# A change to a kernel

A Trainium2 kernel in raw Bass. Each change is traced through the code before it is run; then its result is given, and at the end why.

## The inputs

From the reference program:

~~~python
kernel_name = 'mk_flamingo_gated_d1_seqx_r8_82ab09'
~~~

The reference program's inputs, by name, type and shape:

~~~text
x: float32 [8, 128, 256]
ctx_2048: float32 [8, 128, 256]
g_xattn: float32 [1]
g_ffn: float32 [1]
L0_xattn_Wq: float32 [128, 128]
L0_xattn_bq: float32 [128]
L0_xattn_Wk: float32 [128, 128]
L0_xattn_bk: float32 [128]
L0_xattn_Wv: float32 [128, 128]
L0_xattn_bv: float32 [128]
L0_xattn_Wo: float32 [128, 128]
L0_xattn_bo: float32 [128]
L0_ffn_w_router: float32 [256, 32]
L0_ffn_corr_bias: float32 [32]
L0_ffn_gate_w: float32 [32, 256, 176]
L0_ffn_up_w: float32 [32, 256, 176]
L0_ffn_down_w: float32 [32, 176, 256]
L0_ffn_sh_gate_w: float32 [256, 352]
L0_ffn_sh_up_w: float32 [256, 352]
L0_ffn_sh_down_w: float32 [352, 256]
~~~

## The kernel

This version passes the check below. Parts that the changes do not touch are left out, as marked.

~~~python
from contextlib import ExitStack
import concourse.bass as bass
from concourse import mybir
F32 = mybir.dt.float32
F16 = mybir.dt.float16
I32 = mybir.dt.int32
U32 = mybir.dt.uint32
ALU = mybir.AluOpType
ACT = mybir.ActivationFunctionType
AXX = mybir.AxisListType.X
B, C, T = 8, 128, 256
NH, KC = 16, 8
NG, NJ = 4, 4
NE, M = 32, 176
MH = M // 2
KT = T // 128
GROUPS, TOPG, TOPK = 8, 4, 6
SCALE = float(KC) ** -0.5
# ... lines 19 to 25 stand in the diff
N = B * C
# ... lines 27 to 33 stand in the diff
WW = KT * 2 * 2 * M
WD = 2 * 2 * T
WX = WW + WD
TABLE_STEPS = 12
# ... lines 38 to 44 stand in the diff
         "B5", "NMT", "LG", "QS", "B6", "B7"]
POOL_TURNS = ["values", "weights0", "split", "context", "weights1", "weights2", "row", "weights3", "send0", "send1",
              "xT", "send2"]
# ... lines 48 to 54 left out
def build(nc, x, ctx_in, g_xattn, g_ffn, Wq, bq, Wk, bk, Wv, bv, Wo, bo, w_router, corr_bias,
          gate_w, up_w, down_w, sh_gate_w, sh_up_w, sh_down_w, out):
    with ExitStack() as stack:
        def sb(name, shape, dt=F32):
            return stack.enter_context(nc.sbuf_tensor(name, shape, dt))
        def sem(name):
            return stack.enter_context(nc.semaphore(name))
        ident = sb("ident", [128, 128])
        zeros = sb("zeros", [128, 128])
        ones = sb("ones", [128, NE])
# ... lines 65 to 71 left out
        tg = sb("tg", [128, 2])
        wr = sb("wr", [128, KT, NE])
        corr = sb("corr", [128, NE])
        xs = sb("xs", [128, B, T])
# ... lines 76 to 82 left out
        ctxb = sb("ctxb", [128, B + 1, T])
# ... lines 84 to 91 left out
        wide = sb("wide", [128, (2 * 2 * NJ * NG * T) // 2 + NP * NG * T])
# ... lines 93 to 96 left out
        vM = sb("vM", [128, 2, KT, NJ, 128])
        nmx = sb("nmx", [128, KT, NJ, NG, 32])
        Pb = wide[:, 2 * half_wide:].rearrange("p (n g t) -> p n g t", n=NP, g=NG)
        ring_w = wide[:, 0:WR * WX // 2].bitcast(F16)
        rD = sb("rD", [128, T])
        on = sb("on", [128, T])
# ... lines 103 to 108 left out
        s1 = sb("s1", [128, 1])
        xc = sb("xc", [128, T])
        xn2 = sb("xn2", [128, T])
# ... lines 112 to 118 stand in the diff
        tri16 = sb("tri16", [128, 128], F16)
# ... lines 120 to 131 stand in the diff
        filling = sb("filling", [128, PAY])
        tb = sb("tb", [128, 4, NE])
        over = sb("over", [128, NE, 8])
        cols = sb("cols", [128, 9])
        delta = sb("delta", [128, 2, NE])
        row_of = sb("row_of", [1, 128], I32)
        expert_of = sb("expert_of", [1, 128], I32)
# ... lines 139 to 146 stand in the diff
        sg = sb("sg", [128, 2, M])
# ... lines 148 to 154 stand in the diff
        bxT = sb("bxT", [128, 2, 2, KT, 128], F16)
        bsg = sb("bsg", [128, 2, M])
        bh = sb("bh", [128, 2, M])
# ... lines 158 to 166 stand in the diff
            return ps[:, 2 * s:2 * s + 2, :].rearrange("p a b -> p (a b)")
        def od(par):
            return ps[:, 6 + par, :]
# ... lines 170 to 176 left out
        pool_setup = sem("pool_setup")
        pool_zeroed = sem("pool_zeroed")
        setup_done = sem("setup_done")
# ... lines 180 to 202 left out
        rt_step = sem("rt_step")
        w_in = [sem(f"w_in{i}") for i in range(RAW)]
# ... lines 205 to 214 left out
        y_done = sem("y_done")
        acc_done = sem("acc_done")
        fin_done = sem("fin_done")
# ... lines 218 to 225 stand in the diff
        table_filled = sem("table_filled")
        table_ready = sem("table_ready")
        bx_in = [sem(f"bx_in{j}") for j in range(WB)]
# ... lines 229 to 231 left out
        bid_done = sem("bid_done")
# ... lines 233 to 235 left out
        bsilu_done = sem("bsilu_done")
        bh_done = sem("bh_done")
        bhT_filled = sem("bhT_filled")
# ... lines 239 to 251 stand in the diff
        block = stack.enter_context(nc.Block())
        def wait_filled(eng, job, n):
            eng.wait_ge(filled[slot(job)], use(job, n) + 1)
        def wait_emptied(eng, job, n):
            eng.wait_ge(emptied[slot(job)], use(job, n) + 1)
        def link(eng, semaphore, base, count):
            done = [0]
            def step(instruction):
                done[0] += 1
                assert done[0] <= count
                instruction.then_inc(semaphore, 1)
                eng.wait_ge(semaphore, base + done[0])
            return step
# ... lines 265 to 274 left out
        def blocks(eng, step, begin=lambda b, count: None):
            def steps(start, b, count):
                given = begin(b, count)
                for u in range(count):
                    step(b + u, (start + u) % WB, u, given)
            first = 2 * WB - 1
            rounds = (NB - (WB - 1) - first) // WB
            steps(0, 0, first)
            with eng.Fori(0, rounds) as t:
                steps(first, t * WB + first, WB)
            steps(first, first + WB * rounds, NB + 2 - first - WB * rounds)
        def entries(engine, row, b, count, top):
            return nc.values_load_multi_w_load_instructions(
                row[0:1, bass.ds(b, count)], engines=[engine], min_val=0, max_val=top,
                skip_runtime_bounds_check_because="the tables' entries are bounded by how they are made")[1]
        def since(b, k):
            return not isinstance(b, int) or b >= k
# ... lines 292 to 302 left out
        def _(sp):
            for i, w in enumerate((Wq, Wk, Wv, Wo)):
                sp.dma_start(wnat[:, i, :], w).then_inc(consts_in, 16)
            for i, v in enumerate((bq, bk, bv, bo)):
                sp.dma_start(bias[:, i:i + 1], v.rearrange("(p a) -> p a", a=1)).then_inc(consts_in, 16)
            sp.dma_start(ctxb[:, 0:B, :], ctx_in.rearrange("b p t -> p b t")).then_inc(ctx_in_s, 16)
            for i, v in enumerate((g_xattn, g_ffn)):
                sp.dma_start(gates[:, i:i + 1], v.partition_broadcast(128)).then_inc(consts_in, 16)
            sp.dma_start(wr[:, :, :], w_router.rearrange("(k p) e -> p k e", p=128)).then_inc(consts_in, 16)
            sp.dma_start(corr[:, :], corr_bias.partition_broadcast(128)).then_inc(consts_in, 16)
            def load_expert(par, gate, up, down):
                sp.dma_start(wraw[:, par, :, 0, :], gate.rearrange("(k p) m -> p k m", p=128)).then_inc(w_in[par], 16)
                sp.dma_start(wraw[:, par, :, 1, :], up.rearrange("(k p) m -> p k m", p=128)).then_inc(w_in[par], 16)
# ... lines 316 to 325 stand in the diff
                for i in range(4):
                    r = n * 4 + i
                    sp.wait_ge(w_lo, r * 2 + 2)
                    if kind < B - 1:
                        load_expert(i, gate_w[r + RAW], up_w[r + RAW], down_w[r + RAW])
                    elif i < 2:
                        half = slice(i * M, (i + 1) * M)
                        load_expert(i, sh_gate_w[:, half], sh_up_w[:, half], sh_down_w[half, :])
                    if kind > 0 or i > 0:
                        sp.wait_ge(stored, r * 16)
                    sp.dma_start(PACK[r], pk[:, i % 2, :]).then_inc(stored, 16)
            periods(sp, period)
            sp.wait_ge(stored, 16 * NE)
            sp.wait_ge(p_used, 8 * B)
            def fetch_expert(e, u):
                sp.dma_start(ring_w[:, WX * u:WX * u + WX], PACK[e]).then_inc(experts_in, 16)
            for e in range(WR):
# ... lines 343 to 348 stand in the diff
                    last_block = sp.value_load(blocks_to[0:1, bass.ds(t * WR + u, 1)], min_val=1, max_val=NB + 1)
# ... lines 350 to 363 stand in the diff
            sp.wait_ge(out_done, 16 * (B // 2))
        @block.gpsimd
        def _(pool):
            pool.sem_inc(send_tick, 1)
            pool.wait_ge(memsets, 1)
            nc.gpsimd.affine_select(out=ident[:, :], in_=zeros[:, :], compare_op=ALU.not_equal, fill=1.0, base=0,
                                    pattern=[[-1, 128]], channel_multiplier=1).then_inc(pool_setup, 1)
            nc.gpsimd.affine_select(out=ob[:, 0:NG], in_=zeros[:, 0:NG], compare_op=ALU.not_equal, fill=1.0,
                                    base=-ROW, pattern=[[-32, NG]], channel_multiplier=1).then_inc(pool_setup, 1)
            nc.gpsimd.affine_select(out=tri[:, :], in_=zeros[:, :], compare_op=ALU.is_ge, fill=1.0, base=0,
                                    pattern=[[-1, 128]], channel_multiplier=1).then_inc(pool_setup, 1)
            nc.gpsimd.iota(counting[:, 0:NE + 1], pattern=[[CAP, NE + 1]], base=1, channel_multiplier=0)\
                .then_inc(pool_setup, 1)
            nc.gpsimd.iota(counting[:, NE + 1:2 * NE + 2], pattern=[[CAP, NE + 1]], base=0, channel_multiplier=1)\
# ... lines 378 to 385 stand in the diff
                nc.gpsimd.tensor_tensor(qkl[:, :, :], qk32[:, :, :], qkh[:, :, :], ALU.subtract).then_inc(split_lo, 1)
            def mask_v(par):
                for s in range(KT):
                    for J in range(NJ):
                        cols = slice(KC * J, KC * J + KC)
                        nc.gpsimd.tensor_tensor(
                            vM[:, par, s, J, :].rearrange("p (g c) -> p g c", c=32)[:, :, cols],
                            v32[:, s, :].rearrange("p (g c) -> p g c", c=32)[:, :, cols],
                            zeros[:, :].rearrange("p (g c) -> p g c", c=32)[:, :, cols], ALU.add).then_inc(v_masked, 1)
            def place_ctx(b):
                nc.gpsimd.tensor_tensor(ctxv[:, 0:128], ctxb[:, b, 0:128], zeros[:, :], ALU.add).then_inc(ctx_placed, 1)
                nc.gpsimd.tensor_tensor(ctxv[:, 128:T], ctxb[:, b, 128:T], zeros[:, :], ALU.add).then_inc(ctx_placed, 1)
            pool.wait_ge(ctx_in_s, 16)
            place_ctx(0)
            for tile in (vM[:, :, :, :, :], q2M[:, :, :, :, :]):
# ... lines 401 to 408 stand in the diff
            pool.wait_ge(proj0_filled, 1)
            place_ctx(1)
            def low_weights(r, i):
# ... lines 412 to 414 left out
                nc.gpsimd.tensor_tensor(W[:, par, :, 1, :], wraw[:, i, :, :, :].rearrange("p k a m -> p k (a m)"),
                                        W[:, par, :, 0, :], ALU.subtract).then_inc(w_lo, 1)
                nc.gpsimd.tensor_tensor(D[:, par, :, 1, :], draw[:, i, :, :], D[:, par, :, 0, :], ALU.subtract)\
                    .then_inc(w_lo, 1)
# ... lines 419 to 431 stand in the diff
            def send(c, par, ks=range(TOPK)):
                if ks[0] == 0:
# ... lines 434 to 436 left out
                    nc.gpsimd.tensor_tensor(tick[:, 0:1], zeros[:, 0:1], zeros[:, 0:1], ALU.add).then_inc(send_tick, 1)
                for k in ks:
                    nc.gpsimd.indirect_dma_start(XS, bass.IndirectOffsetOnAxis(ap=place[:, par, k:k + 1], axis=0),
                                                 pay[:, par, :], None).then_inc(sent[par], 16)
            def period(kind, n):
                par = kind % 2
                for job in POOL_TURNS:
# ... lines 444 to 452 left out
                    elif job == "xT" and has(kind, "XT"):
                        c = n - 2
                        wait_emptied(pool, "XT", n)
                        nc.gpsimd.tensor_tensor(xT[:, c, :, 1, :], xT32[:, :, :], xT[:, c, :, 0, :], ALU.subtract)\
# ... lines 457 to 462 left out
                    elif job == "row" and has(kind, "WO"):
                        fill_row(n, par)
                    elif job[0:4] == "send" and has(kind, "RK"):
                        k = 2 * int(job[4])
# ... lines 467 to 491 stand in the diff
            act.wait_ge(consts_in, 16 * 12)
            act.activation(tg[:, :], gates[:, :], ACT.Tanh).then_inc(tanh_done, 1)
# ... lines 494 to 496 left out
            def evacuate_qkv(src, semaphore, each):
# ... lines 498 to 501 left out
                act.activation(v32[:, :, :], src[:, 512:768].rearrange("p (a b) -> p a b", a=KT), ACT.Copy)\
# ... lines 503 to 521 left out
            act.wait_ge(setup_done, 2)
# ... lines 523 to 528 left out
            def scale_weights(r, i, kind):
                act.wait_ge(w_in[i], (r - i) * (48 // RAW) + 48)
                act.activation(wraw[:, i, :, :, :], wraw[:, i, :, :, :], ACT.Copy, scale=WS).then_inc(w_scaled, 1)
                act.activation(draw[:, i, :, :], draw[:, i, :, :], ACT.Copy, scale=WS).then_inc(w_scaled, 1)
# ... lines 533 to 535 left out
                act.activation(D[:, i % 2, :, 0, :], draw[:, i, :, :], ACT.Copy).then_inc(d_hi, 1)
            def period(kind, n):
                par = kind % 2
                c = n - 2
                for job in TURNS:
# ... lines 541 to 575 left out
                    elif job == "LG":
                        wait_filled(act, job, n)
                        act.wait_ge(rt_step, ROUTE_STEPS * c)
                        act.activation(el[:, :], ring(job)[:, 0:NE], ACT.Exp, scale=-1.0).then_inc(emptied[slot(job)], 1)
            periods(act, period)
            def high(i, buf, fresh=False):
# ... lines 582 to 584 left out
                act.activation(hT[:, buf, 0, :, :], ps[0:MH, 2 + buf, 0:256].rearrange("p (c t) -> p c t", c=2),
                               ACT.Copy).then_inc(hT_hi, 1)
            for i in range(2 * B):
                buf = i % 2
# ... lines 589 to 591 left out
                act.activation(sg[:, buf, :], ps[:, buf, 0:M], ACT.Silu, scale=1.0 / WS).then_inc(silu_done, 1)
                if i >= 1:
                    high(i - 1, 1 - buf, i < 3)
# ... lines 595 to 601 stand in the diff
            def fetch(b, j, row):
                if since(b, WB):
                    act.wait_ge(bid_done, b - WB + 1)
                act.dma_start(bx[:, j, :], XS[bass.ds(row, 128)]).then_inc(bx_in[j], 16)
            def keep_xT(b, buf):
                if not until(b):
                    return
                loads = act.value_load(loads_of[0:1, bass.ds(b, 1)], min_val=16, max_val=16 * NE)
                act.wait_ge(experts_in, loads)
                act.wait_ge(bxT_filled, b + 1)
                if since(b, 2):
                    act.wait_ge(bgu_done, b - 1)
                act.activation(bxT[:, buf, :, :, :],
# ... lines 615 to 621 stand in the diff
                if until(b):
                    act.wait_ge(bgu_done, b + 1)
                    if isinstance(b, int) and b >= 2:
                        act.wait_ge(bh_done, b - 1)
                    act.activation(bsg[:, buf, :], ps[:, buf, 0:M], ACT.Silu, scale=1.0 / WS).then_inc(bsilu_done, 1)
                if until(b + WB - 1):
                    fetch(b + WB - 1, (j + WB - 1) % WB, rows[u])
                if since(b, 1) and until(b - 1):
                    act.wait_ge(bhT_filled, b)
                    if since(b, 3):
# ... lines 632 to 643 stand in the diff
            blocks(act, step, begin)
        @block.tensor
        def _(pe):
# ... lines 647 to 651 left out
            pe.wait_ge(pool_setup, 1)
# ... lines 653 to 662 left out
            def stack_rows(dst, side, semaphore):
                for J in range(NJ):
                    cols = slice(T * J, T * J + T)
# ... lines 666 to 676 left out
            pe.wait_ge(setup_done, 2)
# ... lines 678 to 716 left out
            def rank(c, dst, semaphore):
                pe.wait_ge(rt_step, ROUTE_STEPS * (c + 1))
# ... lines 719 to 771 left out
            def gate_up(i, k, par, fresh):
                buf = k % 2
# ... lines 774 to 790 left out
            def down(i, buf, par, fresh):
                pe.wait_ge(hT_lo, i + 1)
                if not fresh:
                    pe.wait_ge(acc_done, i - 1 + B)
# ... lines 795 to 804 left out
            for i in range(2 * B + 2):
# ... lines 806 to 819 left out
                if i == TABLE_AT:
                    pe.wait_ge(tb_step, TABLE_STEPS)
# ... lines 822 to 825 left out
            def turn_x(b, j):
                if not until(b):
                    return
                buf = j % 2
                pe.wait_ge(bx_in[j], (b - j) * 4 + 16)
                for k in range(2 * KT):
                    part = slice(128 * k, 128 * k + 128)
# ... lines 833 to 837 left out
            def step(b, j, u, places):
                buf = j % 2
                place_2, place_0 = places[u], places[u + 2]
                turn_x(b + 1, (j + 1) % WB)
                if until(b):
                    pe.wait_ge(bxT_done, b + 1)
                    n = 0
                    for k in range(KT):
                        for a, w in ((0, 0), (0, 1), (1, 0)):
                            last = pe.matmul(ps[:, buf, 0:2 * M], bxT[:, buf, a, k, :],
                                             ring_w[:, bass.ds(place_0 + (2 * k + w) * 2 * M, 2 * M)],
                                             start=(n == 0), stop=(n == 5))
                            n += 1
                    last.then_inc(bgu_done, 1)
                if since(b, 1) and until(b - 1):
                    pe.wait_ge(bh_done, b)
                    for c in range(2):
                        last = pe.transpose(ps[0:MH, 3 - buf, 128 * c:128 * c + 128],
                                            bh[:, 1 - buf, MH * c:MH * c + MH], ident[:, :])
                    last.then_inc(bhT_filled, 1)
                if since(b, 2) and until(b - 2):
                    pe.wait_ge(bhT_done, b - 1)
                    n = 0
                    for c in range(2):
                        for a, w in ((0, 0), (0, 1), (1, 0)):
                            last = pe.matmul(ps[:, 4 + buf, 0:T], bhT[:, buf, a, c, :],
                                             ring_w[0:MH, bass.ds(place_2 + (WW + (2 * c + w) * T), T)],
                                             start=(n == 0), stop=(n == 5))
                            n += 1
                    last.then_inc(by_filled, 1)
            pe.wait_ge(acc_done, 3 * B)
# ... lines 869 to 873 left out
        def _(dve):
            dve.memset(zeros[:, :], 0.0).then_inc(memsets, 1)
            for tile in (nmx[:, :, :, :, :], pick[:, :, :, :, :, :], onesM[:, :, :]):
                dve.memset(tile, 0.0).then_inc(memsets, 1)
            dve.memset(filling[:, :], 0.0).then_inc(memsets, 1)
            dve.memset(ctxb[:, B, :], 0.0).then_inc(memsets, 1)
            dve.memset(ones[:, :], 1.0).then_inc(memsets, 1)
            dve.memset(ones16[:, :], 1.0).then_inc(memsets, 1)
            dve.memset(pk[64:128, :, WW:WX], 0.0).then_inc(memsets, 1)
# ... lines 883 to 885 left out
            dve.memset(delta[:, 0, 0:NE - 1], float(WX)).then_inc(memsets, 1)
            by_slot = delta[:, 0, :].rearrange("p (a b) -> p a b", b=WR)
            dve.wait_ge(memsets, 12)
            dve.memset(by_slot[:, 0:NE // WR - 1, WR - 1], -float(WX * (WR - 1))).then_inc(memsets, 1)
            dve.memset(delta[:, 1, 0:NE - 1], 1.0).then_inc(memsets, 1)
            dve.memset(emsum[:, :], 0.0).then_inc(dp_step, 1)
# ... lines 892 to 903 stand in the diff
                for r in rows:
                    for J in range(NJ):
                        dve.tensor_copy(pick[:, which, J, :, r, :], by_group[:, J, :, :])
            dve.tensor_reduce(onesrow[:, :], ob[:, 0:NG], AXX, ALU.max).then_inc(setup_done, 1)
            dve.wait_ge(setup_done, 2)
            dve.wait_ge(x_in, 16)
            for b in range(B):
                dve.bn_stats(st[:, b, :], xs[:, b, :]).then_inc(ln1, 1)
# ... lines 912 to 937 left out
            for k in range(B):
                dve.memset(acc[:, k, :], 0.0).then_inc(acc_done, 1)
# ... lines 940 to 949 left out
            def stack_maxima(n, par, kind):
# ... lines 951 to 953 left out
                dve.tensor_tensor(q2S[:, :, :], ring("NMT").rearrange("p (j t) -> p j t", j=NJ), qS[:, par, :, :],
                                  ALU.add).then_inc(emptied[slot("NMT")], 1)
# ... lines 956 to 969 left out
            def residual(n):
# ... lines 971 to 976 left out
                step(dve.scalar_tensor_tensor(out=xs[:, c, :], in0=wo_t[:, :], scalar=1.0, in1=xs[:, c, :],
                                              op0=ALU.mult, op1=ALU.add, accum_out=st2[:, 0:1]))
                step(dve.tensor_scalar(mv2[:, 0:1], st2[:, 0:1], 1.0 / T, None, ALU.mult))
                step(dve.tensor_scalar(xc[:, :], xs[:, c, :], mv2[:, 0:1], None, ALU.subtract))
                step(dve.scalar_tensor_tensor(out=wo_t[:, :], in0=xc[:, :], scalar=1.0, in1=xc[:, :], op0=ALU.mult,
                                              op1=ALU.mult, accum_out=st2[:, 1:2]))
                step(dve.tensor_scalar(ve2[:, :], st2[:, 1:2], 1.0 / T, EPS, ALU.mult, ALU.add))
            def norm_x1(n, kind):
                c = n - 2
                if kind > 2:
                    wait_filled(dve, "XT", n - 1)
                dve.wait_ge(pay_step, 3 * c)
                step = link(dve, rs_step, (RSQRT_STEPS + 1) * c, RSQRT_STEPS + 1)
# ... lines 990 to 996 stand in the diff
                q = row(2).rearrange("p (g q) -> p g q", q=NQ)
                pair = q.rearrange("p g (a b) -> p g a b", b=2)
                hi, lo = row(3, 16), row(4, 16)
                hv, lv = hi.rearrange("p (g a) -> p g a", a=2), lo.rearrange("p (g a) -> p g a", a=2)
                def best(values, width, count, r):
                    dve.tensor_copy(row(r + 1, 8), values[:, 0:8])
                    step(dve.max(row(r, 8), values))
                    kth = row(r, 8)[:, count - 1:count]
                    step(dve.tensor_scalar(row(r + 1, width), values, kth, None, ALU.is_gt))
                    step(dve.tensor_reduce(row(r + 2, 1), row(r + 1, width), AXX, ALU.add))
                    step(dve.tensor_scalar(row(r + 3, width), values, kth, None, ALU.is_equal))
                    step(dve.tensor_tensor_scan(row(r + 4, width), ones[:, 0:width], row(r + 3, width), row(r + 2, 1),
# ... lines 1009 to 1019 left out
                elif part == 1:
                    step(dve.tensor_tensor(row(5, 8), hv[:, :, 0], hv[:, :, 1], ALU.max))
                    step(dve.tensor_tensor(row(6, 8), hv[:, :, 0], hv[:, :, 1], ALU.min))
                    step(dve.tensor_tensor(row(7, 8), lv[:, :, 0], lv[:, :, 1], ALU.max))
                    step(dve.tensor_tensor(row(8, 8), row(6, 8), row(7, 8), ALU.max))
                    step(dve.tensor_tensor(row(9, 8), row(5, 8), row(8, 8), ALU.add))
                    gm = best(row(9, 8), 8, TOPG, 10)
                    gmb = gm.unsqueeze(2).to_broadcast([128, GROUPS, NQ])
                    step(dve.tensor_tensor(row(16).rearrange("p (g q) -> p g q", q=NQ), q, gmb, ALU.mult))
                    step(dve.tensor_scalar(row(9, 8), gm, -1.0, 3.0e38, ALU.add, ALU.mult))
                    step(dve.tensor_tensor(row(17).rearrange("p (g q) -> p g q", q=NQ),
                                           row(16).rearrange("p (g q) -> p g q", q=NQ),
                                           row(9, 8).unsqueeze(2).to_broadcast([128, GROUPS, NQ]), ALU.add))
# ... lines 1033 to 1040 stand in the diff
                step(dve.tensor_tensor(dp[:, 1, :], dp[:, 0, :], em16[:, :], ALU.mult))
                dve.tensor_copy(dp[:, 2, 8:16], dp[:, 1, 0:8])
                step(dve.max(dp[:, 2, 0:8], dp[:, 1, :]))
                step(dve.tensor_scalar(place[:, par, :], dp[:, 2, 0:TOPK], -1.0, None, ALU.add))
                step(dve.tensor_tensor(emsum[:, :], emsum[:, :], em16[:, :], ALU.add))
            def high_weights(r, i, kind):
# ... lines 1047 to 1050 left out
                dve.tensor_copy(W[:, par, :, 0, :], wraw[:, i, :, :, :].rearrange("p k a m -> p k (a m)"))\
# ... lines 1052 to 1094 left out
            def low(i, buf):
                dve.wait_ge(hT_hi, i + 1)
                dve.tensor_tensor(hT[:, buf, 1, :, :], ps[0:MH, 2 + buf, 0:256].rearrange("p (c t) -> p c t", c=2),
                                  hT[:, buf, 0, :, :], ALU.subtract).then_inc(hT_lo, 1)
            def add(i):
                k = i % B
                dve.wait_ge(y_done, i + 1)
                dve.wait_ge(acc_done, i + 1)
                dve.scalar_tensor_tensor(out=acc[:, k, :], in0=ps[:, 4 + i % 2, 0:T], scalar=1.0 / WS, in1=acc[:, k, :],
                                         op0=ALU.mult, op1=ALU.add).then_inc(acc_done, 1)
            def make_table():
                dve.wait_ge(counts_filled, 1)
                n_e = od(1)[:, 0:NE]
                step = link(dve, tb_step, 0, TABLE_STEPS)
                step(dve.tensor_tensor(pad_place[:, 0:NE], n_e, pad_row[:, 0:NE], ALU.add))
                step(dve.tensor_tensor(over[:, :, :], n_e.unsqueeze(2).to_broadcast([128, NE, 8]), full, ALU.is_gt))
                step(dve.tensor_reduce(tb[:, 0, :], over[:, :, :], AXX, ALU.add))
                step(dve.tensor_tensor_scan(tb[:, 1, :], ones[:, 0:NE], tb[:, 0, :], zeros[:, 0:1], ALU.mult, ALU.add))
                b = number[:, 0:1]
                step(dve.scalar_tensor_tensor(out=tb[:, 2, :], in0=tb[:, 1, :], scalar=b, in1=ones[:, 0:NE],
                                              op0=ALU.is_le, op1=ALU.mult, accum_out=cols[:, 0:1]))
                step(dve.scalar_tensor_tensor(out=tb[:, 3, :], in0=tb[:, 1, :], scalar=b, in1=tb[:, 0, :],
                                              op0=ALU.is_le, op1=ALU.mult, accum_out=cols[:, 1:2]))
                step(dve.tensor_tensor(cols[:, 2:3], b, cols[:, 1:2], ALU.subtract))
# ... lines 1119 to 1130 stand in the diff
                    if i >= 2:
                        dve.wait_ge(hT_filled, i - 1)
                    dve.scalar_tensor_tensor(out=h[:, i % 2, :], in0=ps[:, i % 2, M:2 * M], scalar=1.0 / WS,
                                             in1=sg[:, i % 2, :], op0=ALU.mult, op1=ALU.mult).then_inc(h_done, 1)
                if 1 <= i <= 2 * B:
                    low(i - 1, (i - 1) % 2)
                if i >= 3:
                    add(i - 3)
                if i == RANK_AT:
                    dve.wait_ge(rank7_filled, 1)
                    dve.tensor_tensor(dp[:, 0, :], od(0)[:, 0:NE], first_row, ALU.add).then_inc(rank7_read, 1)
# ... lines 1142 to 1145 left out
                if i == TABLE_AT:
                    dve.wait_ge(table_filled, 1)
                    row, weights, expert = (od(0)[0:1, 128 * k:128 * k + 128] for k in range(3))
                    dve.tensor_scalar(loads_of[:, :], expert, 1.0, 16.0, ALU.add, ALU.mult)
                    dve.tensor_copy(row_of[:, :], row)
                    dve.tensor_copy(place_of[:, 2:130], weights)
                    dve.tensor_copy(expert_of[:, :], expert).then_inc(table_ready, 1)
            for b in range(B):
                dve.wait_ge(acc_done, 2 * B + b + 1)
                dve.scalar_tensor_tensor(out=xs[:, b, :], in0=acc[:, b, :], scalar=tg[:, 1:2], in1=xs[:, b, :],
                                         op0=ALU.mult, op1=ALU.add).then_inc(fin_done, 1)
            def begin(b, count):
                return entries(mybir.EngineType.DVE, expert_of, b, count, NE - 1)
            def step(b, j, u, experts):
                buf = j % 2
# ... lines 1161 to 1171 stand in the diff
                                      bhT[:, 1 - buf, 0, :, :], ALU.subtract).then_inc(bhT_done, 1)
                if since(b, 2) and until(b - 2):
                    dve.wait_ge(by_filled, b)
                    dve.tensor_scalar(by[:, (j - 2) % WB, :], ps[:, 4 + buf, 0:T], 1.0 / WS, None, ALU.mult)\
# ... lines 1176 to 1189 stand in the diff
        "L0_xattn_Wv", "L0_xattn_bv", "L0_xattn_Wo", "L0_xattn_bo", "L0_ffn_w_router", "L0_ffn_corr_bias",
        "L0_ffn_gate_w", "L0_ffn_up_w", "L0_ffn_down_w", "L0_ffn_sh_gate_w", "L0_ffn_sh_up_w", "L0_ffn_sh_down_w"]
_OUT = (8, 128, 256)
# ... lines 1193 to 1205 left out
~~~

## The check

Each version is built for the chip and then run in the instruction-level simulator with its race detector on. The run must end, and the outputs must be finite and agree with the reference within bounds. A version can fail by a data race, a semaphore race, a deadlock, NaN or inf, wrong values, a read of memory that it has not written, or a refusal by the build. The simulator fills memory that was never written with NaN and refuses most reads of bytes that still belong to an earlier tile. The race detector takes semaphore waits and drains, with what follows from them, as order. Queue order serves between TensorE's matmuls and transposes, except in the row-tile case below; on another engine it does not order a compute instruction's write after an earlier compute instruction's read, whatever the distance. It also counts as data races, when nothing orders them, two engines on one PSUM bank and 32-partition quadrant, reads included; two matmuls from different row tiles of one tiling mode into one bank and quadrant; and two Pool instructions in which different Q7 cores both read or both write the same 16 partitions, the cores being counted from each operand's start partition. A wait on an engine's compute instruction covers its earlier compute instructions. Most reads of SBUF or PSUM bytes last written under another tensor's name are refused, padding included.

## Change 1, to the kernel above

~~~diff
--- before.py
+++ after.py
@@ -19,7 +19,7 @@
 EPS = 1e-5
 WS = 64.0
 ROW = 3 * KC
-ROUTE_STEPS = 29
+ROUTE_STEPS = 30
 RSQRT_STEPS = 11
 RSQRT_C = -2.0 ** 13
 DISPATCH_STEPS = 4
@@ -27,7 +27,9 @@
 CAP = N + 128
 SPARE = NE * CAP
 NB = (N * TOPK + NE * 127) // 128
-PAY = T + 1 + NE
+PAY = T + 2 * NE
+DUMP = TOPK * N
+SPARES = NB - N * TOPK // 128
 RAW = 4
 WB = 4
 WR = 8
@@ -38,7 +40,7 @@
 PACK_AT = ["PROJ", "B2", "A5", "B5"]
 RANK_AT, COUNT_AT, TABLE_AT = 0, 2, 5
 PADS_AT = 4
-POOL_PADS = NE - (2 * B - PADS_AT)
+SP_PADS = NE - (2 * B - PADS_AT)
 RING = 3
 NP = 4
 TURNS = ["A0", "A1", "A2", "WO", "PROJ", "B0", "A3", "B1", "A4", "B2", "XT", "A5", "B3", "KS", "A6", "B4", "A7", "RK",
@@ -112,7 +114,8 @@
         pay = sb("pay", [128, 2, PAY])
         pay16 = [pay[:, i, 0:T].bitcast(F16) for i in range(2)]
         xT32 = sb("xT32", [128, KT, 128])
-        xT = sb("xT", [128, B, KT, 2, 128], F16)
+        xT_room = sb("xT", [128, B * KT * 128])
+        xT = xT_room[:, :].bitcast(F16).rearrange("p (b k a t) -> p b k a t", b=B, k=KT, a=2)
         el = sb("el", [128, NE])
         rt = sb("rt", [128, 24, NE])
         tri = sb("tri", [128, 128])
@@ -120,12 +123,15 @@
         ones16 = sb("ones16", [128, 128], F16)
         em16 = sb("em16", [128, NE], F16)
         emsum = sb("emsum", [128, NE], F16)
-        counting = sb("counting", [128, 2 * (NE + 1) + (B + 1) + 8 * NE], I32)
-        counts = sb("counts", [128, 2 * (NE + 1) + (B + 1) + 8 * NE])
+        counting = sb("counting", [128, 2 * (NE + 1) + (B + 1) + 8 * NE + B + NE + SPARES], I32)
+        counts = sb("counts", [128, 2 * (NE + 1) + (B + 1) + 8 * NE + B + NE + SPARES])
         first_row = counts[:, 0:NE]
         pad_row = counts[:, NE + 1:2 * NE + 2]
         number = counts[:, 2 * NE + 2:2 * NE + 3 + B]
-        full = counts[:, 2 * NE + 3 + B:].rearrange("p (e k) -> p e k", k=8)
+        full = counts[:, 2 * NE + 3 + B:10 * NE + 3 + B].rearrange("p (e k) -> p e k", k=8)
+        first_slot = counts[:, 10 * NE + 3 + B:10 * NE + 3 + 2 * B]
+        dump_row = counts[:, 10 * NE + 3 + 2 * B:]
+        slot_base = sb("slot_base", [128, 2])
         dp = sb("dp", [128, 3, NE])
         place = sb("place", [128, 2, TOPK], U32)
         pad_place = sb("pad_place", [128, NE], U32)
@@ -139,8 +145,9 @@
         loads_of = sb("loads_of", [1, 128], I32)
         place_of = sb("place_of", [1, 2 + 128], I32)
         blocks_to = sb("blocks_to", [1, NE], I32)
-        wraw = sb("wraw", [128, RAW, KT, 2, M])
-        draw = sb("draw", [MH, RAW, 2, T])
+        raw = sb("raw", [128, RAW * (KT * 2 * M + 2 * T)])
+        wraw = raw[:, 0:RAW * KT * 2 * M].rearrange("p (i k a m) -> p i k a m", i=RAW, k=KT, a=2)
+        draw = raw[0:MH, RAW * KT * 2 * M:].rearrange("p (i c n) -> p i c n", i=RAW, c=2)
         pk = sb("pk", [128, 2, WX], F16)
         W = pk[:, :, 0:WW].rearrange("p b (k a m) -> p b k a m", k=KT, a=2)
         D = pk[0:MH, :, WW:WX].rearrange("p b (c a n) -> p b c a n", c=2, a=2)
@@ -148,7 +155,11 @@
         h = sb("h", [128, 2, M])
         hT = sb("hT", [MH, 2, 2, 2, 128], F16)
         acc = sb("acc", [128, B, T])
-        acc1 = vM[:, :, :, :, :].rearrange("p a b c d -> p (a b c d)").rearrange("p (b t) -> p b t", b=B)
+        six = TOPK * T
+        parts = [raw[:, six * i:six * (i + 1)] for i in range(3)]
+        parts += [acc[:, :, :].rearrange("p b t -> p (b t)")[:, 0:six],
+                  vM[:, :, :, :, :].rearrange("p a b c d -> p (a b c d)")[:, 0:six], xT_room[:, 0:six],
+                  wide[:, WR * WX // 2:WR * WX // 2 + six], ctxb[:, :, :].rearrange("p b t -> p (b t)")[:, 0:six]]
         bx = sb("bx", [128, WB, PAY])
         bid = sb("bid", [128, WB], U32)
         ident16 = sb("ident16", [128, 128], F16)
@@ -158,9 +169,9 @@
         bhT = sb("bhT", [MH, 2, 2, 2, 128], F16)
         by = sb("by", [128, WB, T])
         tick = sb("tick", [128, 2])
-        XS = nc.dram_tensor("rows_by_expert", (SPARE + 128, PAY), F32).ap()
+        XS = nc.dram_tensor("rows_by_expert", (SPARE + 128 * SPARES, PAY), F32).ap()
         PACK = nc.dram_tensor("split_weights", (NE, 128, WX), F16).ap()
-        SUM = [nc.dram_tensor(f"routed_sum{i}", (N + 128, T), F32).ap() for i in range(2)]
+        PICKED = nc.dram_tensor("picked_rows", (DUMP + 128 * (NE + SPARES), T), F32).ap()
         ps = stack.enter_context(nc.psum_tensor("ps", [128, 8, 512], F32))
         def ring(job):
             s = slot(job)
@@ -218,8 +229,8 @@
         dp_step = sem("dp_step")
         sent = [sem("sent0"), sem("sent1")]
         pads_sent = sem("pads_sent")
+        spares_in = sem("spares_in")
         more_pads_sent = sem("more_pads_sent")
-        zeroed = sem("zeroed")
         rank7_filled = sem("rank7_filled")
         counts_filled = sem("counts_filled")
         tb_step = sem("tb_step")
@@ -239,13 +250,12 @@
         bhT_done = sem("bhT_done")
         by_filled = sem("by_filled")
         by_done = sem("by_done")
-        added = [sem("added0"), sem("added1")]
-        odd_sum_in = sem("odd_sum_in")
-        even_sum_in = [sem("even_sum_in0"), sem("even_sum_in1")]
+        placed = [sem(f"placed{j}") for j in range(WB)]
+        part_in = [sem(f"part_in{b}") for b in range(B)]
         tail_sum = sem("tail_sum")
         pay_step = sem("pay_step")
         send_tick = sem("send_tick")
-        add_tick = sem("add_tick")
+        place_tick = sem("place_tick")
         rank7_read = sem("rank7_read")
         out_ready = sem("out_ready")
         out_done = sem("out_done")
@@ -316,10 +326,12 @@
                 sp.dma_start(draw[:, par, :, :], down.rearrange("(c p) n -> p c n", p=MH)).then_inc(w_in[par], 16)
             for e in range(RAW):
                 load_expert(e, gate_w[e], up_w[e], down_w[e])
-            sp.wait_ge(acc_done, B)
-            for total in SUM:
-                sp.dma_start(total[0:N].rearrange("(b p) t -> p b t", p=128), acc[:, :, :]).then_inc(zeroed, 16)
-            sp.dma_start(SUM[1][N:N + 128], acc[:, 0, :]).then_inc(zeroed, 16)
+            sp.wait_ge(setup_done, 2)
+            spare = XS[SPARE:SPARE + 128 * SPARES].rearrange("(i p) c -> p i c", p=128)
+            sp.dma_start(spare, filling[:, :].unsqueeze(1).to_broadcast([128, SPARES, PAY])).then_inc(spares_in, 16)
+            sp.wait_ge(spares_in, 16)
+            sp.dma_start(spare[:, :, PAY - 1:PAY], dump_row[:, NE:].unsqueeze(2),
+                         allow_slow_non_contiguous=True).then_inc(spares_in, 16)
             def period(kind, n):
                 if kind >= B:
                     return
@@ -343,6 +355,10 @@
                 if e >= 1:
                     sp.wait_ge(experts_in, 16 * e)
                 fetch_expert(e, e)
+            sp.wait_ge(tb_step, 1)
+            for e in range(0, SP_PADS, 4):
+                for i, row in enumerate(entries(mybir.EngineType.SP, pad_place, e, 4, SPARE)):
+                    sp.dma_start(XS[bass.ds(row, 128)], filling[:, :]).then_inc(pads_sent, 16)
             sp.wait_ge(table_ready, 1)
             with sp.Fori(0, NE // WR - 1) as t:
                 for u in range(WR):
@@ -350,14 +366,11 @@
                     sp.wait_ge(experts_in, t * (16 * WR) + 16 * (u + WR))
                     sp.wait_ge(by_filled, last_block)
                     fetch_expert(t * WR + (WR + u), u)
-            half = B // 2
-            sp.wait_ge(added[1], 16 * (NB // 2))
-            sp.dma_start(acc1[:, :, :], SUM[1][0:N].rearrange("(b p) t -> p b t", p=128)).then_inc(odd_sum_in, 16)
-            sp.wait_ge(added[0], 16 * ((NB + 1) // 2))
-            for i in range(2):
-                sp.dma_start(acc[:, half * i:half * i + half, :],
-                             SUM[0][128 * half * i:128 * half * (i + 1)].rearrange("(b p) t -> p b t", p=128))\
-                  .then_inc(even_sum_in[i], 16)
+            for j in range(WB):
+                sp.wait_ge(placed[j], 16 * ((NB - j + WB - 1) // WB))
+            for b in range(B):
+                sp.dma_start(parts[b], PICKED[TOPK * 128 * b:TOPK * 128 * (b + 1)].rearrange("(p k) t -> p (k t)", k=TOPK))\
+                  .then_inc(part_in[b], 16)
             for b in range(0, B, 2):
                 sp.wait_ge(out_ready, b + 2)
                 sp.dma_start(out[b:b + 2].rearrange("b p t -> p b t"), xs[:, b:b + 2, :]).then_inc(out_done, 16)
@@ -378,8 +391,12 @@
                 .then_inc(pool_setup, 1)
             nc.gpsimd.iota(counting[:, 2 * NE + 2:2 * NE + 3 + B], pattern=[[128, B + 1]], base=0, channel_multiplier=1)\
                 .then_inc(pool_setup, 1)
-            nc.gpsimd.iota(counting[:, 2 * NE + 3 + B:], pattern=[[0, NE], [128, 8]], base=0, channel_multiplier=0)\
-                .then_inc(pool_setup, 1)
+            nc.gpsimd.iota(counting[:, 2 * NE + 3 + B:10 * NE + 3 + B], pattern=[[0, NE], [128, 8]], base=0,
+                           channel_multiplier=0).then_inc(pool_setup, 1)
+            nc.gpsimd.iota(counting[:, 10 * NE + 3 + B:10 * NE + 3 + 2 * B], pattern=[[TOPK * 128, B]], base=-1,
+                           channel_multiplier=TOPK).then_inc(pool_setup, 1)
+            nc.gpsimd.iota(counting[:, 10 * NE + 3 + 2 * B:], pattern=[[128, NE + SPARES]], base=DUMP,
+                           channel_multiplier=1).then_inc(pool_setup, 1)
             nc.gpsimd.memset(kM[:, :, :, :, :], 0.0).then_inc(pool_zeroed, 1)
             def split_low(p):
                 pool.wait_ge(split_hi, p + 1)
@@ -401,8 +418,6 @@
                 nc.gpsimd.memset(tile, 0.0).then_inc(pool_zeroed, 1)
             pool.wait_ge(setup_done, 2)
             pool.wait_ge(pool_zeroed, 3)
-            nc.gpsimd.dma_start(XS[SPARE:SPARE + 128], filling[:, :]).then_inc(sent[0], 16)
-            nc.gpsimd.dma_start(SUM[0][N:N + 128, 0:T], filling[:, 0:T]).then_inc(sent[1], 16)
             pool.wait_ge(qkv0_ready, 3)
             split_low(0)
             mask_v(0)
@@ -419,13 +434,13 @@
             def fill_row(n, par):
                 c = n - 2
                 if not isinstance(n, int) or n > 3:
-                    pool.wait_ge(sent[par], (c - par) * (8 * TOPK) + 16)
+                    pool.wait_ge(sent[par], (c - par) * (8 * TOPK))
                 pool.wait_ge(rs_step, (RSQRT_STEPS + 1) * (c + 1))
                 no = zeros[:, :].unsqueeze(1).to_broadcast([128, KT, 128])
                 high, low = (pay16[par][:, T * i:T * i + T].rearrange("p (k t) -> p k t", k=KT) for i in range(2))
                 x = xn2[:, :].rearrange("p (k t) -> p k t", k=KT)
                 nc.gpsimd.tensor_tensor(high, x, no, ALU.add).then_inc(pay_step, 1)
-                nc.gpsimd.tensor_tensor(pay[:, par, T:T + 1], number[:, bass.ds(c, 1)], zeros[:, 0:1], ALU.add)\
+                nc.gpsimd.tensor_tensor(slot_base[:, par:par + 1], first_slot[:, bass.ds(c, 1)], zeros[:, 0:1], ALU.add)\
                     .then_inc(pay_step, 1)
                 pool.wait_ge(pay_step, 3 * c + 2)
                 nc.gpsimd.tensor_tensor(low, x, high, ALU.subtract).then_inc(pay_step, 1)
@@ -467,25 +482,16 @@
                         send(n - 3, 1 - par, range(k, k + 2))
             periods(pool, period)
             send(B - 1, (B - 1) % 2)
-            pool.wait_ge(tb_step, 1)
-            for e in range(POOL_PADS):
-                nc.gpsimd.indirect_dma_start(XS, bass.IndirectOffsetOnAxis(ap=pad_place[:, e:e + 1], axis=0),
-                                             filling[:, :], None).then_inc(pads_sent, 16)
-            def add_block(b, j, u, given):
+            def place_block(b, j, u, given):
                 if not until(b):
                     return
-                buf = j % 2
                 pool.wait_ge(by_done, b + 1)
                 pool.wait_ge(bid_done, b + 1)
-                if since(b, 2):
-                    pool.wait_ge(added[buf], (b - buf) * 8)
-                pool.wait_ge(add_tick, b)
-                nc.gpsimd.tensor_tensor(tick[:, 1:2], zeros[:, 0:1], zeros[:, 0:1], ALU.add).then_inc(add_tick, 1)
-                nc.gpsimd.indirect_dma_start(SUM[buf], bass.IndirectOffsetOnAxis(ap=bid[:, j:j + 1], axis=0),
-                                             by[:, j, :], None, compute_op=ALU.add).then_inc(added[buf], 16)
-            pool.wait_ge(zeroed, 16 * 3)
-            pool.wait_ge(sent[1], 16)
-            blocks(pool, add_block)
+                pool.wait_ge(place_tick, b)
+                nc.gpsimd.tensor_tensor(tick[:, 1:2], zeros[:, 0:1], zeros[:, 0:1], ALU.add).then_inc(place_tick, 1)
+                nc.gpsimd.indirect_dma_start(PICKED, bass.IndirectOffsetOnAxis(ap=bid[:, j:j + 1], axis=0),
+                                             by[:, j, :], None).then_inc(placed[j], 16)
+            blocks(pool, place_block)
         @block.scalar
         def _(act):
             act.dma_start(xs[:, :, :], x.rearrange("b p t -> p b t")).then_inc(x_in, 16)
@@ -595,7 +601,7 @@
                 if i == PADS_AT:
                     act.wait_ge(tb_step, 1)
                 if i >= PADS_AT:
-                    e = POOL_PADS + i - PADS_AT
+                    e = SP_PADS + i - PADS_AT
                     row, = entries(mybir.EngineType.Activation, pad_place, e, 1, SPARE)
                     act.dma_start(XS[bass.ds(row, 128)], filling[:, :]).then_inc(more_pads_sent, 16)
             high(2 * B - 1, 1)
@@ -615,7 +621,7 @@
                                ps[:, 6 + buf, :].bitcast(F16)[:, 0:512].rearrange("p (a k t) -> p a k t", a=2, k=KT),
                                ACT.Copy).then_inc(bxT_done, 1)
             def begin(b, count):
-                return entries(mybir.EngineType.Activation, row_of, b + WB - 1, count, SPARE)
+                return entries(mybir.EngineType.Activation, row_of, b + WB - 1, count, SPARE + 128 * (SPARES - 1))
             def step(b, j, u, rows):
                 buf = j % 2
                 keep_xT(b + 1, 1 - buf)
@@ -632,12 +638,13 @@
                         act.wait_ge(by_filled, b - 1)
                     act.activation(bhT[:, 1 - buf, 0, :, :], ps[0:MH, 3 - buf, 0:256].rearrange("p (c t) -> p c t", c=2),
                                    ACT.Copy).then_inc(bhT_hi, 1)
-            for par in range(2):
-                act.wait_ge(sent[par], 16 * TOPK * B // 2 + 16)
-            act.wait_ge(pads_sent, 16 * POOL_PADS)
-            act.wait_ge(more_pads_sent, 16 * (NE - POOL_PADS))
+            act.wait_ge(sent[0], 16 * TOPK * B // 2)
+            act.wait_ge(sent[1], 16 * TOPK * B // 2)
+            act.wait_ge(pads_sent, 16 * SP_PADS)
+            act.wait_ge(spares_in, 32)
+            act.wait_ge(more_pads_sent, 16 * (NE - SP_PADS))
             act.wait_ge(table_ready, 1)
-            first_rows = entries(mybir.EngineType.Activation, row_of, 0, WB - 1, SPARE)
+            first_rows = entries(mybir.EngineType.Activation, row_of, 0, WB - 1, SPARE + 128 * (SPARES - 1))
             for b in range(WB - 1):
                 fetch(b, b, first_rows[b])
             keep_xT(0, 0)
@@ -892,12 +899,12 @@
             dve.wait_ge(memsets, 14)
             for J in range(NJ):
                 dve.memset(onesM[:, J, :].rearrange("p (g c) -> p g c", c=32)[:, :, KC * J:KC * J + KC], 1.0)
-            dve.wait_ge(pool_setup, 7)
+            dve.wait_ge(pool_setup, 9)
             dve.tensor_copy(tri16[:, :], tri[:, :])
             dve.tensor_copy(ident16[:, :], ident[:, :])
             dve.tensor_copy(counts[:, :], counting[:, :]).then_inc(setup_done, 1)
             dve.wait_ge(setup_done, 1)
-            dve.tensor_copy(filling[:, T:T + 1], number[:, B:B + 1])
+            dve.tensor_copy(filling[:, T + NE:PAY], dump_row[:, 0:NE])
             dve.memset(full[:, :, 0], -1.0)
             by_group = ident[:, :].rearrange("p (g j c) -> p j g c", g=NG, j=NJ)
             for which, rows in enumerate(((0, 1), (2,), (0, 2), (1,))):
@@ -990,7 +997,7 @@
                 inverse_root(step, ve2[:, :], (s0[:, :], s1[:, :]))
                 step(dve.tensor_scalar(xn2[:, :], xc[:, :], s0[:, 0:1], 1.0 / RSQRT_C, ALU.mult, ALU.mult))
             def route(part, c, par):
-                step = link(dve, rt_step, c * ROUTE_STEPS + (0, 5, 20)[part], (5, 15, 9)[part])
+                step = link(dve, rt_step, c * ROUTE_STEPS + (0, 5, 20)[part], (5, 15, 10)[part])
                 NQ = NE // GROUPS
                 def row(i, w=NE):
                     return rt[:, i, 0:w]
@@ -1033,8 +1040,10 @@
                 else:
                     em = best(row(17), NE, TOPK, 18)
                     dve.wait_ge(pay_step, 3 * c + 3)
-                    step(dve.scalar_tensor_tensor(out=pay[:, par, T + 1:PAY], in0=em, scalar=1.0 / WS, in1=row(1),
+                    step(dve.scalar_tensor_tensor(out=pay[:, par, T:T + NE], in0=em, scalar=1.0 / WS, in1=row(1),
                                                   op0=ALU.mult, op1=ALU.mult))
+                    step(dve.tensor_tensor_scan(pay[:, par, T + NE:PAY], ones[:, 0:NE], em, slot_base[:, par:par + 1],
+                                                ALU.mult, ALU.add))
                     step(dve.tensor_copy(em16[:, :], em))
             def dispatch(c, par):
                 step = link(dve, dp_step, DISPATCH_STEPS * c + 1, DISPATCH_STEPS)
@@ -1119,12 +1128,11 @@
                 step(dve.tensor_scalar(cols[:, 3:4], cols[:, 2:3], 128.0, None, ALU.mult))
                 step(dve.scalar_tensor_tensor(out=cols[:, 4:5], in0=cols[:, 0:1], scalar=float(CAP), in1=cols[:, 3:4],
                                               op0=ALU.mult, op1=ALU.add))
-                step(dve.tensor_scalar(cols[:, 6:7], cols[:, 4:5], float(SPARE), None, ALU.min))
+                step(dve.tensor_scalar(cols[:, 6:7], cols[:, 4:5], float(SPARE + 128 * (SPARES - 1)), None, ALU.min))
                 for k in range(2):
                     step(dve.scalar_tensor_tensor(out=tb[:, 2, :], in0=tb[:, 1, :], scalar=b, in1=delta[:, k, :],
                                                   op0=ALU.is_le, op1=ALU.mult, accum_out=cols[:, 7 + k:8 + k]))
                 dve.tensor_scalar(blocks_to[:, :], tb[0:1, 1, :], 1.0, None, ALU.add)
-            dve.wait_ge(zeroed, 16 * 3)
             for i in range(2 * B + 3):
                 if i < 2 * B:
                     dve.wait_ge(silu_done, i + 1)
@@ -1161,11 +1169,11 @@
                 if until(b):
                     dve.wait_ge(bsilu_done, b + 1)
                     dve.scalar_tensor_tensor(out=bh[:, buf, :], in0=ps[:, buf, M:2 * M],
-                                             scalar=bx[:, j, bass.ds(experts[u] + (T + 1), 1)], in1=bsg[:, buf, :],
+                                             scalar=bx[:, j, bass.ds(experts[u] + T, 1)], in1=bsg[:, buf, :],
                                              op0=ALU.mult, op1=ALU.mult).then_inc(bh_done, 1)
                     if since(b, WB):
-                        dve.wait_ge(added[buf], (b - buf) * 8 - 16)
-                    dve.tensor_copy(bid[:, j:j + 1], bx[:, j, T:T + 1]).then_inc(bid_done, 1)
+                        dve.wait_ge(placed[j], (b - j) * (16 // WB))
+                    dve.tensor_copy(bid[:, j:j + 1], bx[:, j, bass.ds(experts[u] + (T + NE), 1)]).then_inc(bid_done, 1)
                 if since(b, 1) and until(b - 1):
                     dve.wait_ge(bhT_hi, b)
                     dve.tensor_tensor(bhT[:, 1 - buf, 1, :, :], ps[0:MH, 3 - buf, 0:256].rearrange("p (c t) -> p c t", c=2),
@@ -1176,14 +1184,14 @@
                        .then_inc(by_done, 1)
             dve.wait_ge(fin_done, B)
             blocks(dve, step, begin)
-            dve.wait_ge(odd_sum_in, 16)
             for b in range(B):
-                dve.scalar_tensor_tensor(out=xs[:, b, :], in0=acc1[:, b, :], scalar=tg[:, 1:2], in1=xs[:, b, :],
-                                         op0=ALU.mult, op1=ALU.add).then_inc(tail_sum, 1)
-            for b in range(B):
-                dve.wait_ge(even_sum_in[b // (B // 2)], 16)
-                dve.wait_ge(tail_sum, b + 1)
-                dve.scalar_tensor_tensor(out=xs[:, b, :], in0=acc[:, b, :], scalar=tg[:, 1:2], in1=xs[:, b, :],
+                picked = parts[b]
+                dve.wait_ge(part_in[b], 16)
+                step = link(dve, tail_sum, 3 * b, 3)
+                step(dve.tensor_tensor(picked[:, 0:3 * T], picked[:, 0:3 * T], picked[:, 3 * T:6 * T], ALU.add))
+                step(dve.tensor_tensor(picked[:, 0:T], picked[:, 0:T], picked[:, T:2 * T], ALU.add))
+                step(dve.tensor_tensor(picked[:, 0:T], picked[:, 0:T], picked[:, 2 * T:3 * T], ALU.add))
+                dve.scalar_tensor_tensor(out=xs[:, b, :], in0=picked[:, 0:T], scalar=tg[:, 1:2], in1=xs[:, b, :],
                                          op0=ALU.mult, op1=ALU.add).then_inc(out_ready, 1)
     return nc
 _INS = ["x", "ctx_2048", "g_xattn", "g_ffn", "L0_xattn_Wq", "L0_xattn_bq", "L0_xattn_Wk", "L0_xattn_bk",
~~~

### Trace

1. The hunks, in order.
- ROUTE_STEPS becomes 30, PAY = T + 2*NE = 320, DUMP = 6144; NB = 10208//128 = 79, so SPARES = 31. POOL_PADS becomes SP_PADS = 20.
- `xT`, and `wraw` with `draw`, become views of `xT_room` and `raw`. `counting` and `counts` grow by 71 columns. `slot_base` is new.
- `parts` replaces `acc1`. XS gets 31 spare blocks, PICKED replaces SUM, and the semaphores change to match.
- SP writes the spares, sends 20 pads and loads eight parts. Pool runs two more iotas, fills `slot_base` and places blocks by a plain scatter.
- ACT waits and table bounds change. DVE changes `filling`, route, table clamp, bid and final sum.

2. Column layout. Before the tail there are 66 + 9 + 256 = 331 = 10*NE+3+B columns. `first_slot` is 331:339, and `dump_row` is 339:402, 63 = NE+SPARES wide. The declared width is 66+9+256+8+63 = 402. The iota patterns have 256, 8 and 63 elements. `dve.wait_ge(pool_setup, 9)` counts three affine_selects and six iotas, so the copy into `counts` reads written bytes.

3. Is `filling` complete before SP reads it? The memset writes all 320 columns and `memsets` 14 is waited for. `filling[:, T + NE:PAY]` takes 32 dump columns after `setup_done` 1. The later `tensor_reduce` makes `setup_done` 2, and SP waits for 2. A wait on that instruction covers the copy.

4. Spares on SP. The first DMA writes 128 x 31 x 320. `sp.wait_ge(spares_in, 16)` orders the second DMA, which writes column 319 from 128 x 31 x 1. That is 3968 short elements, or 248 per engine over 16 engines, far below the 65,535 descriptor limit given by the Trainium skill's DMA page. ACT waits for 32 before any fetch.

5. Route counts. Part 1 has 5 steps before `best`, 3 after it and a total of 15, so `best` has 7. Part 2 is then 7 + 3 = 10, and 20 + 10 = 30. The links for c=0 end at 30, and c=1 starts at 30. `rank` waits `ROUTE_STEPS * (c + 1)`, after the last copy to `em16`.

6. Slot numbers. `first_slot` at (p,c) is 768c - 1 + 6p. The scan computes state*1 + em, so the k-th chosen expert gets 6(128c+p)+k-1. For c=0, p=0 these are 0 to 5; for c=7, p=127 the last is 6143. All 6144 picked rows are named once. The fp32 values are exact.

7. `slot_base` hazards. Pool writes it with the pay_step increment 3c+2 and then waits for that count; DVE's scan follows `pay_step, 3 * c + 3`. The rewrite for c+2 follows `sent[par]`, whose sends need dispatch of c, after the scan. The three pay_step increments per c remain.

8. `sent` without its starting 16: c=2, par=0 waits 96 = 6*16; c=7, par=1 waits 288 = three sends. ACT's final wait is 16*6*8/2 = 384 = four sends. Lines 434 to 436 of `send` are left out.

9. Pads. SP waits `tb_step, 1`; the first linked step writes `pad_place`. Entries 0 to 19 go by SP, e = 0,4,..,16, four each, 320 increments, matched by `16 * SP_PADS`. ACT sends 20 to 31. Could SP be stuck here? Its earlier fetches need `stored` and `p_used`, products of the finished periods, and `make_table` needs no pad. ACT's wait for pads comes after its own pads are issued, so no cycle forms.

10. Do any destinations repeat? Pad row p of expert e holds 6144+128e+p. Spare i holds 6144+128(32+i)+p in column 31. A spare block has row SPARE + 128(b - total); with total at least 48 and b at most 78 the offset is at most 30 blocks, which is the clamp and the array end. The count of finished experts among 31 ones yields expert 31, so column T+NE+31 is read. Highest destination is 6144+128*63-1, the last PICKED row. Plain scatters therefore hit disjoint rows, within one DMA and between DMAs, and need no mutual order.

11. Ring waits of the tail. At b=4, j=0, DVE waits placed[0] >= 16, block 0. In the loop b=7, j=3 gives 16, block 3; b=78, j=2 gives 304 = 19 scatters, blocks 2 to 74. So `bid` slot j is free. `by` at step b holds block b-2, and its slot's last reader is b-6, waited for at step b-2; steps 79 and 80 rely on waits in 77 and 78. Block b-4 needs by_done from step b-2, already issued, so no deadlock. Only one scatter per placed[j] is in flight, so partial increments cannot mix.

12. `bx` reuse: `act.wait_ge(bid_done, b - WB + 1)` covers the moved bid read and the earlier gate read on DVE; PE's transpose precedes them through bsilu. Each row arrives with all 320 columns: 256 packed, 32 gates and 32 slots.

13. SP's final counts: j=0 82//4=20, j=1 20, j=2 20, j=3 19, sum 79. All scatters have landed before the part loads. Row order `(p k) t -> p (k t)` matches step 6.

14. Are the part buffers free and large enough? six = 1536. `raw` has 4*(704+512) = 4864, above 4608; acc, vM and xT_room have 2048, ctxb 2304. In `wide`, WR*WX//2 = 9728, end 11264, within 12288, past `ring_w`. Old readers: Pool's raw work precedes the tick, and `pool.wait_ge(place_tick, b)` makes later scatters follow its completion. ACT, PE and DVE work precedes by_done 79, which Pool awaits. Pb's reads precede p_used. Each view keeps its one tensor's name, and DMA fills all 128 partitions.

15. Removed waits. `zeroed` protected acc while SP read it for SUM; that read is gone. The starting `sent` and `add_tick` waits leave no dangling waiter among the printed lines.

16. Final sum. Each of three adds is linked, tail_sum 3b+1 to 3b+3, in place on identical elements, 768 then 256 wide twice. That sums six parts: columns 0-2 plus 3-5, then 1 and 2 onto 0. The output op increments out_ready, and SP waits b+2. All operands are SBUF, two tensors, same start partition.

17. Space: 7*31*4 = 868 bytes, 2*71*4 = 568 and 8 more, about 1.4 KiB; the total cannot be formed from the print. Semaphores grow by seven. SP register use for 20 pad rows resembles ACT's loads; the Trainium skill does not say a limit.

18. Weighing: no fault is found. The riskiest new access is the part load into reused buffers, closed by `sp.wait_ge(placed[j], 16 * ((NB - j + WB - 1) // WB))`. Residual doubt lies in hidden lines, SBUF total and builder limits. The forecast is a pass.

Verdict before the run: it passes the check (chance of passing: 83 in 100).

### Result

The version passed the check. It also gave the right result on a Trainium2 chip.

## Why change 1 passed

A near version failed with a data race:

~~~text
RaceCondition: Single-core race (core 0)
WRITE(picked_rows) without proper synchronization with prior op WRITE(picked_rows) that updates placed2 to 48, but this WRITE only waited on placed2 >= 32. Both are SDMA packets (numbered per (queue, engine) ring, over the whole run, in the order their producers registered them): prior is packet #59 on SWDGE queue 0 (qPoolDynamic) engine 4; current is packet #60 on SWDGE queue 0 (qPoolDynamic) engine 0: different SDMA engines of one queue, and nothing but a waited semaphore orders packets across engines. Remedy: wait the earlier DMA's semaphore before issuing the later one, or keep every packe [cut]
[cut]
~~~

From that version to this one (the hunks that bear on the fault; 4 others are left out):

~~~diff
--- before.py
+++ after.py
@@ -30,4 +30,5 @@
 PAY = T + 2 * NE
 DUMP = TOPK * N
+SPARES = NB - N * TOPK // 128
 RAW = 4
 WB = 4
@@ -123,11 +124,12 @@
         em16 = sb("em16", [128, NE], F16)
         emsum = sb("emsum", [128, NE], F16)
-        counting = sb("counting", [128, 2 * (NE + 1) + (B + 1) + 8 * NE + B + 1], I32)
-        counts = sb("counts", [128, 2 * (NE + 1) + (B + 1) + 8 * NE + B + 1])
+        counting = sb("counting", [128, 2 * (NE + 1) + (B + 1) + 8 * NE + B + NE + SPARES], I32)
+        counts = sb("counts", [128, 2 * (NE + 1) + (B + 1) + 8 * NE + B + NE + SPARES])
         first_row = counts[:, 0:NE]
         pad_row = counts[:, NE + 1:2 * NE + 2]
         number = counts[:, 2 * NE + 2:2 * NE + 3 + B]
         full = counts[:, 2 * NE + 3 + B:10 * NE + 3 + B].rearrange("p (e k) -> p e k", k=8)
-        first_slot = counts[:, 10 * NE + 3 + B:10 * NE + 4 + 2 * B]
+        first_slot = counts[:, 10 * NE + 3 + B:10 * NE + 3 + 2 * B]
+        dump_row = counts[:, 10 * NE + 3 + 2 * B:]
         slot_base = sb("slot_base", [128, 2])
         dp = sb("dp", [128, 3, NE])
@@ -168,7 +170,7 @@
         by = sb("by", [128, WB, T])
         tick = sb("tick", [128, 2])
-        XS = nc.dram_tensor("rows_by_expert", (SPARE + 128, PAY), F32).ap()
+        XS = nc.dram_tensor("rows_by_expert", (SPARE + 128 * SPARES, PAY), F32).ap()
         PACK = nc.dram_tensor("split_weights", (NE, 128, WX), F16).ap()
-        PICKED = nc.dram_tensor("picked_rows", (DUMP + 128, T), F32).ap()
+        PICKED = nc.dram_tensor("picked_rows", (DUMP + 128 * (NE + SPARES), T), F32).ap()
         ps = stack.enter_context(nc.psum_tensor("ps", [128, 8, 512], F32))
         def ring(job):
@@ -324,4 +327,10 @@
             for e in range(RAW):
                 load_expert(e, gate_w[e], up_w[e], down_w[e])
+            sp.wait_ge(setup_done, 2)
+            spare = XS[SPARE:SPARE + 128 * SPARES].rearrange("(i p) c -> p i c", p=128)
+            sp.dma_start(spare, filling[:, :].unsqueeze(1).to_broadcast([128, SPARES, PAY])).then_inc(spares_in, 16)
+            sp.wait_ge(spares_in, 16)
+            sp.dma_start(spare[:, :, PAY - 1:PAY], dump_row[:, NE:].unsqueeze(2),
+                         allow_slow_non_contiguous=True).then_inc(spares_in, 16)
             def period(kind, n):
                 if kind >= B:
@@ -387,5 +396,5 @@
             nc.gpsimd.iota(counting[:, 10 * NE + 3 + B:10 * NE + 3 + 2 * B], pattern=[[TOPK * 128, B]], base=-1,
                            channel_multiplier=TOPK).then_inc(pool_setup, 1)
-            nc.gpsimd.iota(counting[:, 10 * NE + 3 + 2 * B:10 * NE + 4 + 2 * B], pattern=[[0, 1]], base=DUMP,
+            nc.gpsimd.iota(counting[:, 10 * NE + 3 + 2 * B:], pattern=[[128, NE + SPARES]], base=DUMP,
                            channel_multiplier=1).then_inc(pool_setup, 1)
             nc.gpsimd.memset(kM[:, :, :, :, :], 0.0).then_inc(pool_zeroed, 1)
@@ -614,5 +622,5 @@
                                ACT.Copy).then_inc(bxT_done, 1)
             def begin(b, count):
-                return entries(mybir.EngineType.Activation, row_of, b + WB - 1, count, SPARE)
+                return entries(mybir.EngineType.Activation, row_of, b + WB - 1, count, SPARE + 128 * (SPARES - 1))
             def step(b, j, u, rows):
                 buf = j % 2
@@ -896,5 +905,5 @@
             dve.tensor_copy(counts[:, :], counting[:, :]).then_inc(setup_done, 1)
             dve.wait_ge(setup_done, 1)
-            dve.tensor_copy(filling[:, T + NE:PAY], first_slot[:, B:B + 1].to_broadcast([128, NE]))
+            dve.tensor_copy(filling[:, T + NE:PAY], dump_row[:, 0:NE])
             dve.memset(full[:, :, 0], -1.0)
             by_group = ident[:, :].rearrange("p (g j c) -> p j g c", g=NG, j=NJ)
@@ -1120,5 +1129,5 @@
                 step(dve.scalar_tensor_tensor(out=cols[:, 4:5], in0=cols[:, 0:1], scalar=float(CAP), in1=cols[:, 3:4],
                                               op0=ALU.mult, op1=ALU.add))
-                step(dve.tensor_scalar(cols[:, 6:7], cols[:, 4:5], float(SPARE), None, ALU.min))
+                step(dve.tensor_scalar(cols[:, 6:7], cols[:, 4:5], float(SPARE + 128 * (SPARES - 1)), None, ALU.min))
                 for k in range(2):
                     step(dve.scalar_tensor_tensor(out=tb[:, 2, :], in0=tb[:, 1, :], scalar=b, in1=delta[:, k, :],
~~~

The riskiest place is the plain scatter into `PICKED`. `place_block` waits only for `by_done`, `bid_done` and `place_tick`, so scatters from different slots can be in flight together. Nothing orders two of them that name one row.

The near version gave every padding row the same destinations. `filling[:, T + NE:PAY]` broadcast one column, base `DUMP` plus partition, and `PICKED` had only `DUMP + 128` rows. Pads of different experts, and all spare blocks, therefore wrote the same 128 dump rows. The message reports two writes of `picked_rows`, the earlier one raising `placed2` to 48, with only 32 waited for, in packets on different engines. The exact blocks are not printed; two scatters that both carry padding rows are the likely pair.

Here `pattern=[[128, NE + SPARES]], base=DUMP` makes 63 separate groups of 128 rows. `dump_row[:, 0:NE]` gives each expert its own group, and `dump_row[:, NE:]` gives each spare block its own, written into column `PAY - 1`, which expert 31 reads. The clamp `SPARE + 128 * (SPARES - 1)` lets each spare block fetch its own XS rows. Real rows take slots 0 to 6143 once each. With disjoint rows no order between scatters is needed. The rule comes from the message; the Trainium skill's DMA page agrees that nothing orders DMAs across the 16 engines.

The trace in hindsight. Step 10 decided it: disjoint destinations, the property that the near version lacked.

Step 11 holds in "Only one scatter per placed[j] is in flight". The bid copy of block b waits only for block b-4's scatter, and that scatter is the last earlier one on `placed[j]`, so this holds for bid; recounted, `(b - j) * (16 // WB)` gives 16 at b=4 and 304 at b=78. The words therefore stand, and so does the sum 79 in step 13. Recomputed, 402 columns, 30 route steps, 11264 words and row offset 30 also agree. 

Step 8 left `send`'s hidden lines open, and step 17 the space total and registers; the build and run settle these. The chip run gave the right result.

To carry over. When ordered accumulating scatters are replaced by plain scatters that may overlap in flight, list every destination row, padding and spare blocks included, and check that no two scatters name the same one.
